# A change to a kernel

A Trainium2 kernel in raw Bass for eight cores. Each change is traced through the code before it is run; then its result is given, and at the end why.

## The inputs

From the reference program:

~~~python
kernel_name = 'mk_seq_preln_d1_jaxref_r4_5c32e5'
_drawn_inputs = setup_inputs
def setup_inputs(seed: int=0):
    np.random.seed(seed)
    _w = jnp.asarray
    def _L0_attn_setup():
        import jax, jax.numpy as jnp
        import numpy as np
        B, T, D, C = (4, 2048, 256, 64)
        key = jax.random.key(seed)
        k1, k2, k3 = jax.random.split(key, 3)
        out = jax.random.normal(k1, (B, T, D), jnp.float32)
        W_write = jax.random.normal(k2, (D, D), jnp.float32) / np.float32(np.sqrt(D))
        W_read = jax.random.normal(k3, (D, D), jnp.float32) / np.float32(np.sqrt(D))
        decay = jnp.float32(4.6)
        log_alpha = jnp.log(jnp.float32(0.03))
        return {'out': out, 'W_write': W_write, 'W_read': W_read, 'decay': decay, 'log_alpha': log_alpha}
    _L0_attn_in = _L0_attn_setup()
    def _L0_ffn_setup():
        import jax, jax.numpy as jnp
        import numpy as np
        HID = 256
        INTER = 1024
        RDIM = 128
        HEADS = 4
        NUM_EXPERTS = 4096
        NUM_KEYS = 128
        TOPK = 8
        B, T = (2, 512)
        key = jax.random.key(seed)
        ks = jax.random.split(key, 8)
        s = lambda fan_in: 1.0 / np.sqrt(fan_in)
        return {'hidden_states': jax.random.normal(ks[0], (B, T, HID), jnp.float32), 'Wq': jax.random.normal(ks[1], (HEADS * RDIM, HID), jnp.float32) * s(HID), 'keys': jax.random.normal(ks[2], (HEADS, NUM_KEYS, 2, RDIM // 2), jnp.float32) * s(RDIM // 2), 'down_embed': jax.random.normal(ks[3], (NUM_EXPERTS, HID), jnp.float32) * 0.02, 'up_embed': jax.random.normal(ks[4], (NUM_EXPERTS, HID), jnp.float32) * 0.02, 'Wg': jax.random.normal(ks[5], (INTER, HID), jnp.float32) * s(HID), 'Wu': jax.random.normal(ks[6], (INTER, HID), jnp.float32) * s(HID), 'Wd': jax.random.normal(ks[7], (HID, INTER), jnp.float32) * s(INTER)}
    _L0_ffn_in = _L0_ffn_setup()
    _d = {'L0_attn_out': _L0_attn_in['out'], 'L0_attn_W_write': _L0_attn_in['W_write'], 'L0_attn_W_read': _L0_attn_in['W_read'], 'L0_attn_decay': _L0_attn_in['decay'], 'L0_attn_log_alpha': _L0_attn_in['log_alpha'], 'L0_ffn_Wq': _L0_ffn_in['Wq'], 'L0_ffn_keys': _L0_ffn_in['keys'], 'L0_ffn_down_embed': _L0_ffn_in['down_embed'], 'L0_ffn_up_embed': _L0_ffn_in['up_embed'], 'L0_ffn_Wg': _L0_ffn_in['Wg'], 'L0_ffn_Wu': _L0_ffn_in['Wu'], 'L0_ffn_Wd': _L0_ffn_in['Wd']}
    _x0 = _d['L0_attn_out']
    _d['L0_attn_out'] = jax.random.normal(jax.random.fold_in(jax.random.key(seed), 1), (8, 512, 256), dtype=_x0.dtype)
    del _x0
    return _d
def setup_inputs(seed=0):
    import zlib
    import numpy as np
    out = dict(_drawn_inputs(seed))
    spreads = {}
    factors = {'L0_ffn_Wq': 8.0, 'L0_ffn_keys': 8.0, 'L0_ffn_down_embed': 8.0, 'L0_ffn_up_embed': 8.0}
    for name, (base, spread) in spreads.items():
        noise = np.random.default_rng([zlib.crc32(name.encode()), seed]).standard_normal(out[name].shape)
        drawn = base * np.exp(spread * noise) if base else spread * noise
        out[name] = jnp.asarray(drawn.astype(out[name].dtype))
    for name, factor in factors.items():
        out[name] = (out[name] * factor).astype(out[name].dtype)
    return out
~~~

## The kernel

This version passes the check below. Parts that the changes do not touch are left out, as marked.

~~~python
from contextlib import ExitStack
import concourse.bass as bass
from concourse import mybir
ALU = mybir.AluOpType
ACT = mybir.ActivationFunctionType
F32, F16, BF16, I32, U32 = mybir.dt.float32, mybir.dt.float16, mybir.dt.bfloat16, mybir.dt.int32, mybir.dt.uint32
AX_X = mybir.AxisListType.X
NCORES = 8
P = 128
T, D = 512, 256
NQ = T // P
KC = D // P
INTER = 1024
NIC = INTER // P
HEADS, NK, TOPK, HALF = 4, 128, 8, 64
PICKS = HEADS * TOPK
NE = 4096
NI = NE // P
EPS = 1e-5
X_SCALE = 2.0 ** 10
W_SCALE = 2.0 ** 14
P_SCALE = 2.0 ** 12
HALVES = ((0, 0), (0, 1), (1, 0))
EXPONENT = 0x7F800000
PIECE = 1024
NPIECE = 2 * KC * NE // PIECE
NDOWN = NPIECE // 2
BLOCKS = NI // NDOWN
NCHUNK = 4
CHUNK = P // NCHUNK
BUILD = CHUNK // 2
# ... lines 32 to 37 left out
def dense_kernel(nc, x, wwrite, wreadT, scalars, wq, keys, down, up, wg, wu, wd,
                 ident_d, diffs_d, causal_d, iota_d, rank_d, out):
    ctx = ExitStack()
    with ctx:
# ... lines 42 to 44 left out
        def sem(name):
            if name not in sems:
                sems[name] = ctx.enter_context(nc.semaphore(name))
            return sems[name]
        class Region:
            def __init__(self, whole, start=0):
                self.whole, self.at = whole, start
            def take(self, n, dt=F32):
                words = n if dt in (F32, I32, U32) else n // 2
                v = self.whole[:, self.at:self.at + words]
                self.at += words
                assert self.at <= self.whole.shape[1], self.at
                return v if dt == F32 else v.bitcast(dt)
        embs = sbuf("embs", NPIECE * PIECE)
        raw_emb = embs[:, :]
        parts = embs[:, :].bitcast(F16).rearrange("p (m s c) -> p m s c", m=NPIECE, s=2)
        def down_w(s, k, i):
            at = k * BLOCKS * P + (i % BLOCKS) * P
            return parts[:, i // BLOCKS, s, at:at + P]
# ... lines 64 to 69 left out
        def up_w(s, i):
            at = (i % BLOCKS) * D
# ... lines 72 to 80 left out
        x2n = a.take(NQ * D).rearrange("p (q d) -> p q d", q=NQ)
        g_s = embs[:, 0:NDOWN * PIECE].bitcast(F16).rearrange("p (n i s t) -> p n s i t", n=2, s=2, i=NI)
        zone = sbuf("zone", NI * T)
        silu_z = zone[:, :].rearrange("p (i t) -> p i t", i=NI)
# ... lines 85 to 91 stand in the diff
        ww_sb = e.take(KC * D).rearrange("p (k d) -> p k d", k=KC)
# ... lines 93 to 102 stand in the diff
        sim = s.take(NQ * 8 * NK).rearrange("p (q g k) -> p q g k", q=NQ, g=8)
        s = Region(one_hot)
# ... lines 105 to 110 left out
            return b_sb[:, n].rearrange("p (b j r) -> p b j r", b=BUILD // LANES, r=LANES)[:, g // LANES, :, g % LANES]
# ... lines 112 to 119 stand in the diff
        P_LATE = s.at
        p_late = [s.take(NI // 2 * QUARTER * NQ).rearrange("p (i t) -> p i t", i=NI // 2) for _ in range(4)]
# ... lines 122 to 129 left out
        x2s = s.take(2 * KC * T, F16).rearrange("p (s k t) -> p s k t", s=2, k=KC)
        x1 = s.take(NQ * D).rearrange("p (q d) -> p q d", q=NQ)
        p_late += [x1[:, 2 * n:2 * n + 2].rearrange("p q d -> p (q d)").rearrange("p (i t) -> p i t", i=NI // 2) for n in range(2)]
        hit_p = small[:, s.at:s.at + PER_GROUP].bitcast(F16).rearrange("p (n s b i r) -> p n s b i r", n=2, s=2, b=BUILD // A_LANES, r=A_LANES)
        top = s.take(2 * NQ * HEADS * TOPK).rearrange("p (g q h k) -> p g q h k", g=2, q=NQ, h=HEADS)
        topi = s.take(2 * NQ * HEADS * TOPK, U32).rearrange("p (g q h k) -> p g q h k", g=2, q=NQ, h=HEADS)
# ... lines 136 to 144 stand in the diff
        table = s.take(3 * NQ * PICKS).rearrange("p (n c) -> p n c", n=3)
        tab16 = s.take(4 * P, F16).rearrange("p (n t) -> p n t", n=4)
# ... lines 147 to 151 left out
        rank = s.take(TOPK)
# ... lines 153 to 157 left out
        def bank(n, count=1):
            return psum[:, 512 * n:512 * (n + count)]
        PAIR = (0, 4, 6, 2)
        SCORE_BANK = (4, 5, 0, 1)
        FOLD_BANK = (6, 7, 0, 1)
# ... lines 163 to 172 stand in the diff
        mx, mxr, pw, rp, ws = (10 * n for n in range(5))
        SIM_OUT, GATE_IN, H_SCALE, MLP_OUT, Z_IN0, Z_IN, PROB, EXP_OUT = range(50, 58)
        DEC, LA, NEG, POS, NAB, EXPN, LNN, LOGG, ALPHA, EPSILON = range(60, 70)
        SQUARES = 72
        UNUSED = 80
        def weight_parts(m):
# ... lines 179 to 192 stand in the diff
        ITEMS += [(0, n, range(NI // 2 + h * NI // 4, NI // 2 + (h + 1) * NI // 4)) for h in range(2) for n in range(4)]
        ITEMS += [(1, n, range(0, NI)) for n in (2, 3)] + [(1, n, range(NI // 2, NI)) for n in (0, 1)]
# ... lines 195 to 200 left out
        def g_full(k):
            n = len(ITEMS[k][2]) * QUARTER * NQ
            if n < PIECE:
                at = k % 4 * PIECE // 2
# ... lines 205 to 237 left out
                sp.dma_start(dst, src).then_inc(sem("const_in"), 16)
# ... lines 239 to 260 left out
        def _(pe):
            def three(dst, stat, mov, ks=KC):
                n = 0
                for k in range(ks):
                    for s, m in HALVES:
                        last = pe.matmul(dst, stat(s, k), mov(m, k), start=(n == 0), stop=(n == 3 * ks - 1))
                        n += 1
                return last
# ... lines 269 to 306 left out
            def summed(dst, src, done):
                pe.matmul(dst, ones, src, start=True, stop=True).then_inc(sem(done), 1)
            pe.wait_ge(sem("squares"), 1)
# ... lines 310 to 319 left out
            def reads(n):
                pe.wait_ge(sem("v_out"), n + 1)
                for q in (2 * n, 2 * n + 1):
                    pe.wait_ge(sem("att"), q + 1)
                    for s in range(q + 1):
                        last = pe.matmul(bank(4 + n)[:, (q % 2) * D:(q % 2 + 1) * D], att[s][:, (q - s) * P:(q - s + 1) * P],
                                         v_sb[:, s, :], start=(s == 0), stop=(s == q))
# ... lines 327 to 333 stand in the diff
                for s, m in HALVES:
                    if (s, m) == (1, 0):
                        pe.wait_ge(sem("x2_lo"), KC * (q // 2 + 1))
# ... lines 337 to 341 left out
            reads(0)
# ... lines 343 to 374 stand in the diff
                    pe.wait_ge(sem("mlp_free"), c - 3)
# ... lines 376 to 398 stand in the diff
                pe.wait_ge(sem("indices"), 1)
# ... lines 400 to 403 left out
            def scatter(n):
                pe.wait_ge(sem(f"a_in{n // 2 % 2}"), 16 * NQ * (n // 4 + 1))
                pe.wait_ge(sem("b_built"), n // 2 + 1)
# ... lines 407 to 413 stand in the diff
                        pe.wait_ge(sem("p_late"), n - 1)
# ... lines 415 to 434 left out
            for i in range(NI):
                z(i)
                if i == DOWN_SUM_AFTER:
                    pe.wait_ge(sem("squared"), 1)
                    pe.wait_ge(sem("mlp_free"), NIC)
                    summed(bank(TABLE_SUM_BANK)[:, 0:1], col(mx + DN), "e_summed")
                if i == UP_SUM_AFTER:
                    pe.wait_ge(sem("upw_squared"), 1)
                    pe.wait_ge(sem("dn_scales"), 2)
                    summed(bank(TABLE_SUM_BANK)[:, 1:2], col(mx + UP), "e_summed")
                if i == TABLES_AFTER:
                    tables()
                if i in DOWN_AFTER:
                    mlp_down(DOWN_AFTER.index(i))
                for n, at in enumerate(SCATTER_AFTER):
                    if i == at:
                        scatter(n)
            pe.wait_ge(sem("z_out"), NI - 1)
# ... lines 453 to 461 left out
        def _(act):
            def copy(dst, src, scale=1.0):
                return act.activation(dst, src, ACT.Copy, scale=scale)
            def load_table(func, n):
                act.activation(col(UNUSED + n), col(EPSILON), func).then_inc(sem("table_loaded"), 1)
            def root_of_variance(norm, n):
                tiles = slice(0, NQ) if norm == "ln1" else slice(2 * n, 2 * n + 2)
                act.wait_ge(sem(norm + "_var"), n + 1)
                act.activation(std[:, tiles], mv[:, tiles, 1], ACT.Sqrt, bias=col(EPSILON)).then_inc(sem(norm + "_std"), 1)
            def normalised(norm, n, dst, src, tiles, done):
                act.wait_ge(sem(norm + "_scale"), n + 1)
                for q in tiles:
                    last = act.activation(dst[:, q], src[:, q], ACT.Identity, bias=shift[:, q:q + 1], scale=r1[:, q:q + 1])
                last.then_inc(sem(done), 1)
# ... lines 476 to 491 left out
                    act.wait_ge(sem("squares"), n)
                act.activation(squared[n][:, 0:src.shape[1]], src, ACT.Square, accum_out=into).then_inc(sem("squares"), 1)
# ... lines 494 to 499 left out
            raw_up = raw_gu[:, KC * INTER:]
# ... lines 501 to 505 left out
            def kf_hi(n):
                act.wait_ge(sem("kf_full"), n + 1)
                copy(kf_s[:, 0, n // 2, n % 2 * 512:(n % 2 + 1) * 512], bank(FOLD_BANK[n]), col(ws + KF)).then_inc(sem("kf_hi"), 1)
            def x2_hi(half):
                act.wait_ge(sem("t2_full"), half + 1)
                copy(x2s[:, 0].rearrange("p k (t q) -> p k q t", q=NQ)[:, :, 2 * half:2 * half + 2],
                     bank(2 + half).rearrange("p (k q t) -> p k q t", k=KC, q=2), X_SCALE).then_inc(sem("x2_hi"), 1)
            def table_squares(n):
                act.wait_ge(sem(f"dn_in{n}" if n < 4 else f"upw_in{n - 4}"), 16)
                squares(3 + n, raw_emb[:, n * LOOK:(n + 1) * LOOK], col(SQUARES + n) if n else col(mx + DN0))
            root_of_variance("ln2", 0)
            act.wait_ge(sem("kf_scales"), 1)
# ... lines 518 to 544 stand in the diff
                    act.wait_ge(sem("mlp_free"), c - 1)
                act.activation(gate[:, c % 2], bank(PAIR[c % 4]), ACT.Silu, scale=col(GATE_IN)).then_inc(sem("gate"), 1)
            def h_hi(c):
                act.wait_ge(sem("mlp_free"), c + 1)
                copy(h_s[:, 0, c], h32[:, c % 3]).then_inc(sem("h_hi"), 1)
            def emb_hi(m):
                act.wait_ge(sem("dn_scales"), 1 if m < 2 else 2)
                if m >= NSCALED:
                    act.wait_ge(sem("emb_lo"), m - NSCALED + 1)
                copy(scaled[:, m % NSCALED], raw_emb[:, m * PIECE:(m + 1) * PIECE], col(ws + (DN0 if m < 2 else DN))).then_inc(sem("dn_scaled"), 1)
                act.wait_ge(sem("dn_scaled"), m + 1)
                copy(parts[:, m, 0], scaled[:, m % NSCALED]).then_inc(sem("emb_hi"), 1)
            def up_hi_piece(m):
                if m == 0:
                    act.wait_ge(sem("upw_scales"), 1)
                    act.wait_ge(sem("emb_lo"), NDOWN - 2)
                if m >= 2:
                    act.wait_ge(sem("up_piece_lo"), m - 1)
                at = (NDOWN + m) * PIECE
# ... lines 564 to 570 stand in the diff
                    act.wait_ge(sem("perm_in"), 16 * NCHUNK * NQ)
                copy(p_late[n], bank(4 + 2 * (n % 2), 2).rearrange("p (t i) -> p i t", i=NI)[:, NI // 2:]).then_inc(sem("p_late"), 1)
            def g_hi(k):
                act.wait_ge(sem("g32"), k + 1)
                if k == 0:
                    act.wait_ge(sem("z_full"), NI // 2)
                if k == 4:
                    act.wait_ge(sem("z_full"), 3 * NI // 4)
                if k == WHOLE:
                    act.wait_ge(sem("z_full"), NI)
                if ITEMS[k][0] >= 2:
                    act.wait_ge(sem("up"), ITEMS[k][0] - 1)
# ... lines 583 to 604 stand in the diff
                    act.wait_ge(sem("tab_full"), 1)
# ... lines 606 to 612 stand in the diff
                    load_table(ACT.Silu, 4)
                for n, at in enumerate(UP_SQUARES_AFTER):
# ... lines 615 to 625 left out
        def _(dve):
            def chained(name):
                count = [0]
                def link(ins):
                    count[0] += 1
                    ins.then_inc(sem(name), 1)
                    dve.wait_ge(sem(name), count[0])
                return link
            def split(dst, src, scale, hi):
                return dve.scalar_tensor_tensor(dst, src, scale, hi, ALU.mult, ALU.subtract)
            def step_past():
                dve.sem_inc(sem("dve_steps"), 1)
            def moments(src, tiles):
# ... lines 639 to 650 stand in the diff
                link(dve.reciprocal(r0[:, part], std[:, part]))
                link(dve.tensor_tensor(step[:, part], r0[:, part], r0[:, part], ALU.mult))
# ... lines 653 to 655 left out
            def normalise(dst, src, tiles, done):
                for q in tiles:
                    last = dve.tensor_scalar(dst[:, q], src[:, q], mv[:, q, 0:1], r1[:, q:q + 1], ALU.subtract, ALU.mult)
                last.then_inc(sem(done), 1)
            def largest(n, v, done):
                dve.tensor_reduce(col(n), v, AX_X, ALU.max, apply_absolute_value=True).then_inc(sem(done), 1)
# ... lines 662 to 670 left out
            def root_scales(first, n, link, total):
                for run in root_scale_steps(first, n, total):
                    link(run())
# ... lines 674 to 682 left out
            for q in range(NQ):
                if q % 2 == 0:
                    dve.wait_ge(sem(f"x_in{q // 2}"), 16)
                moments(xin, (q,)).then_inc(sem("ln1_stats"), 1)
            for q in range(NQ - 1):
# ... lines 688 to 694 stand in the diff
            dve.wait_ge(sem("scal_chain"), 1)
# ... lines 696 to 726 left out
            dve.tensor_scalar(col(ws + KF), col(rp + KF), W_SCALE, None, ALU.mult).then_inc(sem("kf_scales"), 1)
            dve.wait_ge(sem("gate_in"), 16)
            largest(mx + WG, raw_gu[:, 0:KC * INTER], "w_max")
            dve.wait_ge(sem("w_max"), 1)
# ... lines 731 to 739 stand in the diff
                for k in range(KC):
                    hi, lo = (x2s[:, m, k].rearrange("p (t q) -> p q t", q=NQ)[:, 2 * half:2 * half + 2] for m in range(2))
                    split(lo, bank(2 + half)[:, 2 * k * P:2 * (k + 1) * P].rearrange("p (q t) -> p q t", q=2), X_SCALE,
                          hi).then_inc(sem("x2_lo"), 1)
            dve.wait_ge(sem("xsum"), 1)
            def after_attention(n):
                dve.wait_ge(sem("r_full"), n + 1)
# ... lines 747 to 778 stand in the diff
# ... lines 779 to 784 left out
                dve.tensor_tensor(comb, top[:, 0, q, :, :].unsqueeze(3).to_broadcast([P, HEADS, 8, 8]),
                                  top[:, 1, q, :, :].unsqueeze(2).to_broadcast([P, HEADS, 8, 8]), ALU.add).then_inc(sem("top_chain"), 1)
            def top8_pairs(q):
                dve.wait_ge(sem("top_chain"), 4 * q + 1)
                step_past()
# ... lines 790 to 795 stand in the diff
# ... lines 796 to 803 left out
            def hidden(c):
                dve.wait_ge(sem("gate"), c + 1)
                if c >= 3:
                    dve.wait_ge(sem("h_lo"), c - 2)
                dve.scalar_tensor_tensor(h32[:, c % 3], bank(PAIR[c % 4] + 1), col(H_SCALE), gate[:, c % 2],
# ... lines 809 to 839 stand in the diff
                e3 = esub.rearrange("p (g k) -> p g k", k=8)
                link(dve.tensor_reduce(esum, e3, AX_X, ALU.add))
                link(dve.reciprocal(esum, esum))
                dve.tensor_tensor(table[:, 2, :].rearrange("p (g k) -> p g k", k=8), e3,
                                  esum.unsqueeze(2).to_broadcast([P, NQ * HEADS, 8]), ALU.mult).then_inc(sem("probs"), 1)
            def add_mlp(half):
# ... lines 846 to 852 stand in the diff
# ... lines 853 to 859 left out
                def by_token(m, lanes, count):
                    part = tab16[:, m, t0:t0 + BUILD].rearrange("p (b r) -> p b r", r=lanes)
# ... lines 862 to 866 left out
                    dve.wait_ge(sem("tab_lo"), 1)
# ... lines 868 to 885 left out
                    dve.wait_ge(sem("z_out"), NI // 2)
                if k == THIRD:
                    dve.wait_ge(sem("z_out"), 3 * NI // 4)
                if k == LAST_CUT:
                    dve.wait_ge(sem("z_out"), NI)
                if k == WHOLE:
                    dve.wait_ge(sem("emb_lo"), NDOWN)
# ... lines 893 to 906 left out
            def up_lo_piece(m):
                dve.wait_ge(sem("up_piece_hi"), m + 1)
                at = (NDOWN + m) * PIECE
                split(up_piece(1, m), raw_emb[:, at:at + PIECE], col(ws + UP), up_piece(0, m)).then_inc(sem("up_piece_lo"), 1)
            def finish(c):
                dve.wait_ge(sem("up"), c + 1)
                if c == 0:
                    dve.wait_ge(sem("x1_mlp"), 2)
                dve.scalar_tensor_tensor(xperm[:, c], bank(UP_BANK[c % 2])[:, 0:D], col(EXP_OUT), xperm[:, c],
# ... lines 916 to 981 stand in the diff
            product(3)
# ... lines 983 to 986 left out
# ... lines 987 to 992 stand in the diff
# ... lines 993 to 1020 left out
        def _(pool):
            pool.wait_ge(sem("xhat_first"), 1)
            pool.wait_ge(sem("xhat_second"), 1)
            pool.tensor_tensor(xin, xin, xhat, ALU.add).then_inc(sem("xsum"), 1)
            pool.wait_ge(sem("causal_in"), 16)
            pool.wait_ge(sem("decay_exp"), 1)
# ... lines 1027 to 1037 stand in the diff
                pool.wait_ge(sem("emb_hi"), m + 1)
                pool.tensor_tensor(parts[:, m, 1], scaled[:, m % NSCALED], parts[:, m, 0], ALU.subtract).then_inc(sem("emb_lo"), 1)
# ... lines 1040 to 1065 stand in the diff
    import numpy as np
# ... lines 1067 to 1107 left out
~~~

## The check

Each version is built for the chip and then run in the instruction-level simulator with its race detector on. The run must end, and the outputs must be finite and agree with the reference within bounds. A version can fail by a data race, a semaphore race, a deadlock, NaN or inf, wrong values, a read of memory that it has not written, or a refusal by the build. The simulator fills memory that was never written with NaN and refuses most reads of bytes that still belong to an earlier tile. The race detector takes semaphore waits and drains, with what follows from them, as order. Queue order serves between TensorE's matmuls and transposes, except in the row-tile case below; on another engine it does not order a compute instruction's write after an earlier compute instruction's read, whatever the distance. It also counts as data races, when nothing orders them, two engines on one PSUM bank and 32-partition quadrant, reads included; two matmuls from different row tiles of one tiling mode into one bank and quadrant; and two Pool instructions in which different Q7 cores both read or both write the same 16 partitions, the cores being counted from each operand's start partition. A wait on an engine's compute instruction covers its earlier compute instructions. Most reads of SBUF or PSUM bytes last written under another tensor's name are refused, padding included.

## Change 1, to the kernel above

~~~diff
--- before.py
+++ after.py
@@ -85,7 +85,7 @@
         s = Region(zone)
         raw_gu = s.take(2 * KC * INTER)
         raw_wd = s.take(NIC * D)
-        BLOCKS_RAW = s.at // T
+        BLOCKS_RAW, BLOCKS_MLP = s.at // T, 20
         e = Region(zone, s.at)
         wq_sb = e.take(4 * D).rearrange("p (g d) -> p g d", g=4)
         keys_sb = e.take(4 * NK).rearrange("p (g k) -> p g k", g=4)
@@ -93,10 +93,11 @@
         wr_sb = e.take(KC * D).rearrange("p (k d) -> p k d", k=KC)
         diffs = e.take(T, F16)
         causal = e.take(P, F16)
+        gate = s.take(2 * T).rearrange("p (n t) -> p n t", n=2)
+        h32 = s.take(3 * T).rearrange("p (n t) -> p n t", n=3)
+        s = Region(zone, BLOCKS_MLP * T)
         h_s = s.take(2 * NIC * T, F16).rearrange("p (s c t) -> p s c t", s=2, c=NIC)
         wd_s = s.take(2 * NIC * D, F16).rearrange("p (s c d) -> p s c d", s=2, c=NIC)
-        gate = s.take(2 * T).rearrange("p (n t) -> p n t", n=2)
-        h32 = s.take(3 * T).rearrange("p (n t) -> p n t", n=3)
         one_hot = sbuf("one_hot", 6144)
         s = Region(one_hot)
         kf_s = s.take(2 * KC * 2 * HEADS * NK, F16).rearrange("p (s k n) -> p s k n", s=2, k=KC)
@@ -112,8 +113,7 @@
         late = sbuf("late", 5 * KC * INTER // 2)
         wgu_s = late[:, 0:4 * KC * INTER // 2].bitcast(F16).rearrange("p (s g k n) -> p s g k n", s=2, g=2, k=KC)
         s = Region(late)
-        hit = [s.take(NQ * PICKS * 8, F16).rearrange("p (g k r) -> p g k r", k=8, r=8) for _ in range(2)]
-        hit_key = [s.take(NQ * PICKS * 8, F16).rearrange("p (g k r) -> p g k r", k=8, r=8) for _ in range(2)]
+        hit, hit_key = (s.take(2 * NQ * PICKS * 8, F16).rearrange("p (m k r) -> p m k r", k=8, r=8) for _ in range(2))
         s = Region(late)
         g32 = s.take(2 * QUARTER * P)
         xperm = s.take(NCHUNK * D).rearrange("p (c d) -> p c d", c=NCHUNK)
@@ -136,9 +136,9 @@
         comb = s.take(HEADS * 64).rearrange("p (h a b) -> p h a b", h=HEADS, a=TOPK)
         best = s.take(NQ * PICKS).rearrange("p (q h k) -> p q h k", q=NQ, h=HEADS)
         besti = s.take(NQ * PICKS, U32)
-        rank_of = [s.take(NQ * PICKS, U32) for _ in range(2)]
-        pick = [v.bitcast(F32) for v in rank_of]
-        topf = s.take(2 * NQ * HEADS * TOPK).rearrange("p (g c r) -> p g c r", g=2, r=8)
+        rank_of = s.take(2 * NQ * PICKS, U32).rearrange("p (n c) -> p n c", n=2)
+        pick = rank_of.bitcast(F32)
+        topf = s.take(2 * NQ * HEADS * TOPK, F16).rearrange("p (m r) -> p m r", r=8)
         past = s.take(NQ * PICKS)
         esub = s.take(NQ * PICKS)
         esum = s.take(NQ * HEADS)
@@ -163,10 +163,12 @@
         WARM_UP = 25
         LATE_BUILDS = 5
         UP_BANK = (2, 3)
-        DOWN_BANK = 6
-        TABLE_BANK = 4
-        KEY_SUM_BANK, W_SUM_BANK, TABLE_SUM_BANK = 6, 3, 3
+        DOWN_BANK = (6, 3)
+        TABLE_BANK = 5
+        KEY_SUM_BANK, W_SUM_BANK, TABLE_SUM_BANK = 6, 2, 3
         Z_BANKS = 3
+        def z_bank(i):
+            return bank((0, 1, 4 if i < 2 * BLOCKS else 2)[i % Z_BANKS])
         def col(n, k=1):
             return scal[:, n:n + k]
         KF, WG, WU, WD_, DN0, DN, UP, WQ, KEY = range(9)
@@ -179,14 +181,14 @@
             return (kf_s[:, m].rearrange("p k n -> p (k n)"), wgu_s[:, m, 0].rearrange("p k n -> p (k n)"),
                     wgu_s[:, m, 1].rearrange("p k n -> p (k n)"), wd_s[:, m].rearrange("p c d -> p (c d)"))
         LOOK = NDOWN * PIECE // 4
-        DOWN_AFTER, TABLES_AFTER = (3, 7), 7
-        DOWN_SUM_AFTER, UP_SUM_AFTER = 1, 13
-        UP_PIECE_AFTER = (16, 18, 21, 24, 27, 29, 30, 31)
-        SCATTER_AFTER = (9, 11, 19, 20, 23, 24, 28, 30)
+        DOWN_AFTER, TABLES_AFTER = (7, 19), 10
+        DOWN_SUM_AFTER, UP_SUM_AFTER = 1, 17
+        UP_PIECE_AFTER = (19, 20, 21, 24, 27, 29, 30, 31)
+        SCATTER_AFTER = (15, 15, 18, 20, 23, 24, 28, 30)
         SCATTERS_AFTER_UP = (0, 0, 0, 2)
-        EXP_AFTER = 3
-        DOWN_PIECE_AFTER = (0, 2, 3, 7, 9, 11, 13)
-        UP_SQUARES_AFTER = (7, 7, 9)
+        EXP_AFTER = 6
+        DOWN_PIECE_AFTER = (1, 4, 9, 11, 15, 18)
+        UP_SQUARES_AFTER = (10, 12)
         KEEP_AFTER = (17, 18, 21, 22, 26, 27)
         EARLY = 6
         ITEMS = [(n // 4, n % 4, range(0, NI // 2)) for n in range(EARLY)]
@@ -327,7 +329,8 @@
                 last.then_inc(sem("r_full"), 1)
             def second_transpose(half):
                 pe.wait_ge(sem("x2n_first"), half + 1)
-                pe.wait_ge(sem("x2n_second"), half + 1)
+                if half == 0:
+                    pe.wait_ge(sem("x2n_second"), 1)
                 transposed(bank(2 + half), x2n, half, "t2_full")
             def similarities(q, n):
                 pe.wait_ge(sem("x2_hi"), q // 2 + 1)
@@ -343,32 +346,27 @@
             pe.wait_ge(sem("key_in"), 16)
             pe.wait_ge(sem("key_sums"), 1)
             fold_keys(0)
+            reads(1)
             pe.wait_ge(sem("att"), NQ)
             fold_keys(1)
             second_transpose(0)
-            reads(1)
             pe.wait_ge(sem("kf_lo"), KC)
             similarities(0, 0)
+            similarities(1, 0)
+            second_transpose(1)
             pe.wait_ge(sem("kf_lo"), 2 * KC)
             pe.wait_ge(sem("x1"), 2)
             similarities(0, 1)
-            similarities(1, 0)
             pe.wait_ge(sem("w_max"), 2)
-            pe.wait_ge(sem("squares"), 3)
-            summed(bank(W_SUM_BANK)[:, 0:3], col(mx + WG, 3), "w_summed")
+            pe.wait_ge(sem("squares"), 4)
+            summed(bank(W_SUM_BANK)[:, 0:4], col(mx + WG, 4), "w_summed")
             similarities(1, 1)
+            similarities(2, 0)
+            similarities(2, 1)
             pe.wait_ge(sem("w_sums"), 1)
-            second_transpose(1)
-            for q in range(2, NQ):
-                for n in range(2):
-                    similarities(q, n)
+            similarities(3, 0)
+            similarities(3, 1)
             for c in range(NIC):
-                if c == 2:
-                    pe.wait_ge(sem("squares"), 4)
-                    pe.wait_ge(sem("sim_out"), 8)
-                    summed(bank(PAIR[3] + 1)[:, 0:1], col(mx + DN0), "dn0_summed")
-                if c == 3:
-                    pe.wait_ge(sem("dn_scales"), 1)
                 if c < 4:
                     pe.wait_ge(sem("sim_out"), 2 * c + 2)
                 else:
@@ -376,23 +374,25 @@
                 for g in range(2):
                     if c == 0:
                         pe.wait_ge(sem(("gate_lo", "up_lo")[g]), 1)
-                    if c == NIC // 2:
-                        pe.wait_ge(sem("up_lo"), 2)
                     last = three(bank(PAIR[c % 4] + g), lambda s, k: wgu_s[:, s, g, k, c * P:(c + 1) * P],
                                  lambda s, k: x2s[:, s, k])
                 last.then_inc(sem("gu_full"), 1)
             def z(i):
                 if i < Z_BANKS:
-                    pe.wait_ge(sem("mlp_free"), (5, 8)[i // 2])
+                    pe.wait_ge(sem("mlp_free"), (5, 6)[i // 2])
                 else:
                     pe.wait_ge(sem("z_out"), i - Z_BANKS + 1)
+                if i == 2 * BLOCKS:
+                    pe.wait_ge(sem("mlp_free"), NIC)
                 pe.wait_ge(sem("emb_lo"), i // BLOCKS + 1)
-                three(bank(i % Z_BANKS), lambda s, k: down_w(s, k, i), lambda s, k: x2s[:, s, k]).then_inc(sem("z_full"), 1)
+                three(z_bank(i), lambda s, k: down_w(s, k, i), lambda s, k: x2s[:, s, k]).then_inc(sem("z_full"), 1)
             def mlp_down(half):
                 pe.wait_ge(sem("h_lo"), NIC)
                 pe.wait_ge(sem("down_lo"), 1)
+                if half == 1:
+                    pe.wait_ge(sem("upw_scales"), 1)
                 for n in (2 * half, 2 * half + 1):
-                    last = three(bank(DOWN_BANK + half)[:, (n % 2) * D:(n % 2 + 1) * D], lambda s, c: h_s[:, s, c, n * P:(n + 1) * P],
+                    last = three(bank(DOWN_BANK[half])[:, (n % 2) * D:(n % 2 + 1) * D], lambda s, c: h_s[:, s, c, n * P:(n + 1) * P],
                                  lambda s, c: wd_s[:, s, c, :], ks=NIC)
                 last.then_inc(sem("down_full"), 1)
             def tables():
@@ -407,7 +407,7 @@
                 if n == 0:
                     pe.wait_ge(sem("tab_lo"), 1)
                 elif n == 1:
-                    pe.wait_ge(sem("x1_mlp"), 2)
+                    pe.wait_ge(sem("x1_mlp"), 1)
                 else:
                     pe.wait_ge(sem("p_used"), n - 1)
                     if n - 2 < EARLY:
@@ -518,27 +518,25 @@
             kf_hi(0)
             normalised("ln2", 0, x2n, x1, (1,), "x2n_second")
             kf_hi(2)
+            kf_hi(1)
             x2_hi(0)
-            kf_hi(1)
+            root_of_variance("ln2", 1)
             kf_hi(3)
             act.wait_ge(sem("wd_in"), 16)
             squares(2, raw_wd, col(mx + WD_))
-            root_of_variance("ln2", 1)
-            load_table(ACT.Silu, 3)
-            normalised("ln2", 1, x2n, x1, (3,), "x2n_second")
+            table_squares(0)
+            x2_hi(1)
             def sim_out(q):
                 for n in range(2):
                     act.wait_ge(sem("sim_full"), 2 * q + n + 1)
                     copy(sim[:, q, 4 * n:4 * n + 4].rearrange("p g k -> p (g k)"), bank(PAIR[q] + n),
                          col(SIM_OUT)).then_inc(sem("sim_out"), 1)
-            sim_out(0)
-            x2_hi(1)
             act.wait_ge(sem("w_scales"), 1)
             copy(gate_hi, raw_gu[:, 0:KC * INTER], col(ws + WG)).then_inc(sem("gate_hi"), 1)
-            act.wait_ge(sem("up_scaled"), 1)
-            copy(up_hi, raw_up).then_inc(sem("up_hi"), 1)
+            copy(up_hi, raw_up, col(ws + WU)).then_inc(sem("up_hi"), 1)
+            sim_out(0)
             sim_out(1)
-            table_squares(0)
+            load_table(ACT.Silu, 3)
             def silu_gate(c):
                 act.wait_ge(sem("gu_full"), c + 1)
                 if c >= 2:
@@ -564,7 +562,7 @@
                 copy(up_piece(0, m), raw_emb[:, at:at + PIECE], col(ws + UP)).then_inc(sem("up_piece_hi"), 1)
             def silu_of(i):
                 act.wait_ge(sem("z_full"), i + 1)
-                act.activation(silu_z[:, i], bank(i % Z_BANKS), ACT.Silu, scale=col(Z_IN0 if i < 2 * BLOCKS else Z_IN)).then_inc(sem("z_out"), 1)
+                act.activation(silu_z[:, i], z_bank(i), ACT.Silu, scale=col(Z_IN0 if i < 2 * BLOCKS else Z_IN)).then_inc(sem("z_out"), 1)
             def keep_late(n):
                 act.wait_ge(sem("p_used"), n + 1)
                 if n == 4:
@@ -583,22 +581,28 @@
                 copy(g_part(0, k), g_full(k)).then_inc(sem("g_hi"), 1)
             sim_out(2)
             sim_out(3)
+            silu_gate(0)
             act.wait_ge(sem("down_scaled"), 1)
             copy(down_hi, raw_wd).then_inc(sem("down_hi"), 1)
-            silu_gate(0)
-            for c in range(1, NIC):
+            silu_gate(1)
+            emb_hi(0)
+            table_squares(1)
+            for c in range(2, NIC):
+                h_hi(c - 2)
                 silu_gate(c)
-                h_hi(c - 1)
-                if c in (1, 3, 5):
+                if c in (3, 5):
                     table_squares((c + 1) // 2)
-                if c == 2:
-                    emb_hi(0)
+                if c == 4:
+                    emb_hi(1)
+            h_hi(NIC - 2)
             h_hi(NIC - 1)
             act.wait_ge(sem("gate_lo"), 1)
-            act.wait_ge(sem("up_lo"), 2)
+            act.wait_ge(sem("up_lo"), 1)
             act.wait_ge(sem("down_lo"), 1)
             for i in range(NI):
                 if i == BLOCKS_RAW:
+                    act.wait_ge(sem("h_lo"), NIC)
+                if i == BLOCKS_MLP:
                     act.wait_ge(sem("down_full"), 2)
                 silu_of(i)
                 if i == TABLES_AFTER:
@@ -606,7 +610,7 @@
                     copy(tab16[:, 0:2], bank(TABLE_BANK)[:, 0:2 * P].rearrange("p (n t) -> p n t", n=2)).then_inc(sem("tab_ij"), 1)
                     copy(tab16[:, 2], bank(TABLE_BANK)[:, 2 * P:3 * P], P_SCALE).then_inc(sem("tab_hi"), 1)
                 if i in DOWN_PIECE_AFTER:
-                    emb_hi(1 + DOWN_PIECE_AFTER.index(i))
+                    emb_hi(2 + DOWN_PIECE_AFTER.index(i))
                 if i == EXP_AFTER:
                     act.wait_ge(sem("esub"), 1)
                     act.activation(esub, esub, ACT.Exp).then_inc(sem("exped"), 1)
@@ -639,12 +643,13 @@
                 for q in tiles:
                     last = dve.bn_stats(stats[:, q], src[:, q])
                 return last
-            def norm_scale(norm, n, tiles, link, left):
-                part = slice(tiles[0], tiles[-1] + 1)
+            def variances(norm, left):
                 step_past()
                 for q in left:
                     last = dve.bn_aggr(mv[:, q], stats[:, q])
                 last.then_inc(sem(norm + "_var"), 1)
+            def norm_scale(norm, n, tiles, link):
+                part = slice(tiles[0], tiles[-1] + 1)
                 dve.wait_ge(sem(norm + "_var"), n + 1)
                 link(dve.tensor_scalar(half_var[:, part], mv[:, part, 1], EPS, -0.5, ALU.add, ALU.mult))
                 dve.wait_ge(sem(norm + "_std"), n + 1)
@@ -688,7 +693,8 @@
                 dve.wait_ge(sem("ln1_stats"), q + 1)
                 aggregate(q)
             dve.wait_ge(sem("ln1_stats"), NQ)
-            norm_scale("ln1", 0, range(NQ), chained("ln1_chain"), (3,))
+            variances("ln1", (3,))
+            norm_scale("ln1", 0, range(NQ), chained("ln1_chain"))
             normalise(xhat, xin, (0, 1), "xhat_first")
             dve.wait_ge(sem("scal_in"), 16)
             dve.tensor_scalar(col(NEG), col(DEC), -1.0, None, ALU.mult).then_inc(sem("scal_chain"), 1)
@@ -731,9 +737,10 @@
             dve.tensor_tensor(col(mx + WG), col(mx + WG), col(mx + WG), ALU.mult).then_inc(sem("w_max"), 1)
             kf_hi, gate_hi, up_hi, down_hi = weight_parts(0)
             kf_lo, gate_lo, up_lo, down_lo = weight_parts(1)
+            KF_ORDER = (0, 2, 1, 3)
             def kf_low(n):
                 at = slice(n % 2 * 512, (n % 2 + 1) * 512)
-                dve.wait_ge(sem("kf_hi"), n + 1)
+                dve.wait_ge(sem("kf_hi"), KF_ORDER.index(n) + 1)
                 split(kf_s[:, 1, n // 2, at], bank(FOLD_BANK[n]), col(ws + KF), kf_s[:, 0, n // 2, at]).then_inc(sem("kf_lo"), 1)
             def x2_low(half):
                 dve.wait_ge(sem("x2_hi"), half + 1)
@@ -747,32 +754,35 @@
                 dve.tensor_tensor(x1[:, 2 * n:2 * n + 2].rearrange("p q d -> p (q d)"), bank(4 + n),
                                   xin[:, 2 * n:2 * n + 2].rearrange("p q d -> p (q d)"), ALU.add).then_inc(sem("x1"), 1)
                 dve.wait_ge(sem("x1"), n + 1)
-            def second_norm(n):
-                link = chained(f"ln2_chain{n}")
-                link(moments(x1, (2 * n, 2 * n + 1)))
-                norm_scale("ln2", n, (2 * n, 2 * n + 1), link, (2 * n, 2 * n + 1))
-                normalise(x2n, x1, (2 * n,), "x2n_first")
             after_attention(0)
-            second_norm(0)
+            link = chained("ln2_chain0")
+            link(moments(x1, (0, 1)))
+            variances("ln2", (0, 1))
+            norm_scale("ln2", 0, (0, 1), link)
+            normalise(x2n, x1, (0,), "x2n_first")
             kf_low(0)
             kf_low(2)
+            after_attention(1)
+            link = chained("ln2_chain1")
+            link(moments(x1, (2, 3)))
+            variances("ln2", (2, 3))
             x2_low(0)
+            norm_scale("ln2", 1, (2, 3), link)
+            normalise(x2n, x1, (2, 3), "x2n_first")
             kf_low(1)
             kf_low(3)
-            after_attention(1)
-            second_norm(1)
             link = chained("w_chain")
             dve.wait_ge(sem("w_summed"), 1)
-            link(dve.tensor_copy(col(mxr + WG, 3), bank(W_SUM_BANK)[:, 0:3]))
+            link(dve.tensor_copy(col(mxr + WG, 4), bank(W_SUM_BANK)[:, 0:4]))
             dve.sem_inc(sem("w_sums"), 1)
-            root_scales(WG, 3, link, col(mxr + WG, 3))
+            root_scales(WG, 4, link, col(mxr + WG, 4))
+            dve.sem_inc(sem("w_scales"), 1)
+            x2_low(1)
             link(dve.tensor_scalar(col(GATE_IN), col(pw + WG), 1.0 / (X_SCALE * W_SCALE), None, ALU.mult))
             link(dve.tensor_scalar(col(H_SCALE), col(rp + WG), 1.0 / (8 * X_SCALE * W_SCALE), None, ALU.mult))
-            dve.sem_inc(sem("w_scales"), 1)
-            x2_low(1)
+            link(dve.tensor_scalar(col(Z_IN0), col(pw + DN0), 1.0 / (X_SCALE * W_SCALE), None, ALU.mult))
+            dve.sem_inc(sem("dn_scales"), 1)
             raw_up = raw_gu[:, KC * INTER:]
-            dve.tensor_scalar(raw_up, raw_up, col(ws + WU), None, ALU.mult).then_inc(sem("up_scaled"), 1)
-            dve.tensor_scalar(raw_wd, raw_wd, col(ws + WD_), None, ALU.mult).then_inc(sem("down_scaled"), 1)
             def top8_halves(q):
                 dve.wait_ge(sem("sim_out"), 2 * q + 2)
                 if q:
@@ -790,6 +800,7 @@
                 for g in range(8):
                     last = dve.max_index(topi[:, g // 4, q, g % 4], top[:, g // 4, q, g % 4], sim[:, q, g])
                 last.then_inc(sem("top_chain"), 1)
+            def top8_best(q):
                 dve.wait_ge(sem("top_chain"), 4 * q + 2)
                 step_past()
                 for h in range(HEADS):
@@ -809,31 +820,33 @@
                                          ALU.mult, ALU.mult).then_inc(sem("mlp_free"), 1)
             def ranks():
                 dve.wait_ge(sem("topped"), NQ)
-                dve.tensor_scalar(rank_of[0], besti, 3, None, ALU.logical_shift_right)
-                dve.tensor_scalar(rank_of[1], besti, 7, None, ALU.bitwise_and).then_inc(sem("ranks"), 1)
-                dve.wait_ge(sem("ranks"), 1)
-                dve.wait_ge(sem("const_in"), 32)
-                for g in range(2):
-                    dve.tensor_tensor(hit[g], rank_of[g].rearrange("p (g k) -> p g k", k=8).unsqueeze(3).to_broadcast([P, NQ * HEADS, 8, 8]),
-                                      rank.unsqueeze(1).unsqueeze(1).to_broadcast([P, NQ * HEADS, 8, 8]),
-                                      ALU.is_equal).then_inc(sem("hit"), 1)
-                dve.tensor_copy(topf, topi.rearrange("p g q h r -> p g (q h) r")).then_inc(sem("hit"), 1)
                 bq = best.rearrange("p q h k -> p (q h) k")
                 dve.tensor_tensor(esub.rearrange("p (g k) -> p g k", k=8), bq, bq[:, :, 0:1].to_broadcast([P, NQ * HEADS, 8]),
                                   ALU.subtract).then_inc(sem("esub"), 1)
+                dve.tensor_scalar(rank_of[:, 0], besti, 3, None, ALU.logical_shift_right)
+                dve.tensor_scalar(rank_of[:, 1], besti, 7, None, ALU.bitwise_and).then_inc(sem("ranks"), 1)
+                dve.tensor_copy(topf, topi.rearrange("p g q h r -> p (g q h) r")).then_inc(sem("hit"), 1)
             def select():
-                dve.wait_ge(sem("hit"), 3)
-                dve.tensor_tensor(hit_key[0], hit[0], topf[:, 0].unsqueeze(2).to_broadcast([P, NQ * HEADS, 8, 8]), ALU.mult).then_inc(sem("first_keys"), 1)
-                dve.wait_ge(sem("first_keys"), 1)
-                dve.tensor_reduce(pick[0].rearrange("p (g k) -> p g k", k=8), hit_key[0], AX_X, ALU.add).then_inc(sem("picks"), 1)
-                dve.wait_ge(sem("second_keys"), 1)
-                dve.tensor_reduce(pick[1].rearrange("p (g k) -> p g k", k=8), hit_key[1], AX_X, ALU.add).then_inc(sem("picks"), 1)
+                m = 2 * NQ * HEADS
+                dve.wait_ge(sem("ranks"), 1)
+                dve.wait_ge(sem("const_in"), 32)
+                dve.tensor_tensor(hit, rank_of.rearrange("p n (g k) -> p (n g) k", k=8).unsqueeze(3).to_broadcast([P, m, 8, 8]),
+                                  rank.unsqueeze(1).unsqueeze(1).to_broadcast([P, m, 8, 8]), ALU.is_equal).then_inc(sem("hit"), 1)
+                dve.wait_ge(sem("hit"), 2)
+                dve.tensor_tensor(hit_key, hit, topf.unsqueeze(2).to_broadcast([P, m, 8, 8]), ALU.mult).then_inc(sem("hit_keys"), 1)
+                dve.wait_ge(sem("hit_keys"), 1)
+                dve.tensor_tensor(hit[:, :, :, 0:4], hit_key[:, :, :, 0:4], hit_key[:, :, :, 4:8], ALU.add).then_inc(sem("hit_keys"), 1)
+                dve.wait_ge(sem("hit_keys"), 2)
+                dve.tensor_tensor(hit_key[:, :, :, 0:2], hit[:, :, :, 0:2], hit[:, :, :, 2:4], ALU.add).then_inc(sem("hit_keys"), 1)
+                dve.wait_ge(sem("hit_keys"), 3)
+                dve.tensor_tensor(pick.rearrange("p n (g k) -> p (n g) k", k=8), hit_key[:, :, :, 0], hit_key[:, :, :, 1],
+                                  ALU.add).then_inc(sem("picks"), 1)
             def indices():
-                dve.wait_ge(sem("picks"), 2)
-                dve.tensor_scalar(past, pick[0], float(NI), float(P - 1), ALU.is_ge, ALU.mult).then_inc(sem("past"), 1)
-                dve.tensor_scalar(table[:, 0], pick[0], float(NI - 1), None, ALU.min)
+                dve.wait_ge(sem("picks"), 1)
+                dve.tensor_scalar(past, pick[:, 0], float(NI), float(P - 1), ALU.is_ge, ALU.mult).then_inc(sem("past"), 1)
+                dve.tensor_scalar(table[:, 0], pick[:, 0], float(NI - 1), None, ALU.min)
                 dve.wait_ge(sem("past"), 1)
-                dve.tensor_tensor(table[:, 1], pick[1], past, ALU.max).then_inc(sem("indices"), 1)
+                dve.tensor_tensor(table[:, 1], pick[:, 1], past, ALU.max).then_inc(sem("indices"), 1)
             def softmax():
                 link = chained("softmax_chain")
                 dve.wait_ge(sem("exped"), 1)
@@ -846,7 +859,7 @@
                 dve.wait_ge(sem("down_full"), half + 1)
                 dve.wait_ge(sem("perm_in"), 16 * NCHUNK * NQ)
                 for n in (2 * half, 2 * half + 1):
-                    last = dve.scalar_tensor_tensor(xperm[:, n], bank(DOWN_BANK + half)[:, (n % 2) * D:(n % 2 + 1) * D], col(MLP_OUT),
+                    last = dve.scalar_tensor_tensor(xperm[:, n], bank(DOWN_BANK[half])[:, (n % 2) * D:(n % 2 + 1) * D], col(MLP_OUT),
                                                     xperm[:, n], ALU.mult, ALU.add)
                 last.then_inc(sem("x1_mlp"), 1)
             def build(n):
@@ -916,66 +929,68 @@
                                          ALU.mult, ALU.add).then_inc(sem("fin"), 1)
             dve.wait_ge(sem("gate_hi"), 1)
             split(gate_lo, raw_gu[:, 0:KC * INTER], col(ws + WG), gate_hi).then_inc(sem("gate_lo"), 1)
+            dve.wait_ge(sem("up_hi"), 1)
+            split(up_lo, raw_up, col(ws + WU), up_hi).then_inc(sem("up_lo"), 1)
             top8_halves(0)
+            dve.tensor_scalar(raw_wd, raw_wd, col(ws + WD_), None, ALU.mult).then_inc(sem("down_scaled"), 1)
             top8_pairs(0)
-            link = chained("dn0_chain")
-            dve.wait_ge(sem("dn0_summed"), 1)
-            root_scales(DN0, 1, link, bank(PAIR[3] + 1)[:, 0:1])
-            link(dve.tensor_scalar(col(Z_IN0), col(pw + DN0), 1.0 / (X_SCALE * W_SCALE), None, ALU.mult))
-            dve.sem_inc(sem("dn_scales"), 1)
+            top8_best(0)
+            hidden(0)
             top8_halves(1)
-            hidden(0)
+            hidden(1)
             top8_pairs(1)
-            hidden(1)
+            hidden(2)
+            top8_best(1)
+            hidden(3)
             top8_halves(2)
-            hidden(2)
+            hidden(4)
+            hidden(5)
             top8_pairs(2)
-            hidden(3)
-            hidden(4)
+            top8_best(2)
+            hidden(6)
             top8_halves(3)
-            hidden(5)
-            hidden(6)
+            hidden(7)
+            top8_pairs(3)
+            top8_best(3)
             dve.wait_ge(sem("squares"), 7)
             dve.tensor_copy(col(SQUARES), col(mx + DN0)).then_inc(sem("first_quarter"), 1)
+            ranks()
             dve.wait_ge(sem("first_quarter"), 1)
             dve.tensor_reduce(col(mx + DN), col(SQUARES, 4), AX_X, ALU.add).then_inc(sem("squared"), 1)
-            hidden(7)
-            top8_pairs(3)
+            select()
+            softmax()
+            indices()
             link = chained("dn_chain")
             dve.wait_ge(sem("e_summed"), 1)
             root_scales(DN, 1, link, bank(TABLE_SUM_BANK)[:, 0:1])
             link(dve.tensor_scalar(col(Z_IN), col(pw + DN), 1.0 / (X_SCALE * W_SCALE), None, ALU.mult))
             link(dve.tensor_scalar(col(PROB), col(rp + DN), 16 / P_SCALE, None, ALU.mult))
             dve.sem_inc(sem("dn_scales"), 1)
-            ranks()
-            select()
+            dve.wait_ge(sem("tab_hi"), 1)
+            split(tab16[:, 3], bank(TABLE_BANK)[:, 2 * P:3 * P], P_SCALE, tab16[:, 2]).then_inc(sem("tab_lo"), 1)
+            build(0)
             link = chained("w2_chain")
             link(dve.tensor_tensor(col(MLP_OUT), col(pw + WG), col(pw + WU), ALU.mult))
             link(dve.scalar_tensor_tensor(col(MLP_OUT), col(MLP_OUT), 8 / W_SCALE, col(pw + WD_), ALU.mult, ALU.mult))
-            softmax()
-            indices()
-            dve.wait_ge(sem("upw_in3"), 16)
-            largest(SQUARES + 7, raw_emb[:, (NDOWN * PIECE + 3 * LOOK):], "up_largest")
-            dve.wait_ge(sem("tab_hi"), 1)
-            split(tab16[:, 3], bank(TABLE_BANK)[:, 2 * P:3 * P], P_SCALE, tab16[:, 2]).then_inc(sem("tab_lo"), 1)
-            build(0)
             add_mlp(0)
-            add_mlp(1)
             build(1)
-            dve.wait_ge(sem("up_largest"), 1)
-            dve.tensor_tensor(col(SQUARES + 7), col(SQUARES + 7), col(SQUARES + 7), ALU.mult).then_inc(sem("up_largest"), 1)
+            for n in (2, 3):
+                dve.wait_ge(sem(f"upw_in{n}"), 16)
+                largest(SQUARES + 4 + n, raw_emb[:, NDOWN * PIECE + n * LOOK:NDOWN * PIECE + (n + 1) * LOOK], "up_largest")
             dve.wait_ge(sem("up_largest"), 2)
-            dve.wait_ge(sem("squares"), 10)
+            dve.tensor_tensor(col(SQUARES + 6, 2), col(SQUARES + 6, 2), col(SQUARES + 6, 2), ALU.mult).then_inc(sem("up_largest"), 1)
+            dve.wait_ge(sem("up_largest"), 3)
+            dve.wait_ge(sem("squares"), 9)
             dve.tensor_reduce(col(mx + UP), col(SQUARES + 4, 4), AX_X, ALU.add).then_inc(sem("upw_squared"), 1)
+            build(2)
+            product(0)
+            product(1)
             link = chained("upw_chain")
             dve.wait_ge(sem("e_summed"), 2)
             root_scales(UP, 1, link, bank(TABLE_SUM_BANK)[:, 1:2])
             link(dve.tensor_scalar(col(EXP_OUT), col(pw + DN), 1.0 / 16, None, ALU.mult))
             link(dve.scalar_tensor_tensor(col(EXP_OUT), col(EXP_OUT), 1.0 / W_SCALE, col(pw + UP), ALU.mult, ALU.mult))
             dve.sem_inc(sem("upw_scales"), 1)
-            build(2)
-            product(0)
-            product(1)
             up_lo_piece(0)
             product(2)
             g_lo(0)
@@ -987,6 +1002,7 @@
             product(4)
             g_lo(3)
             product(5)
+            add_mlp(1)
             up_lo_piece(2)
             build(4)
             up_lo_piece(3)
@@ -1027,11 +1043,6 @@
             pool.tensor_tensor(decay_tab[:, 0:P], decay_tab[:, 0:P], causal, ALU.mult).then_inc(sem("decay_tab"), 1)
             kf_hi, gate_hi, up_hi, down_hi = weight_parts(0)
             kf_lo, gate_lo, up_lo, down_lo = weight_parts(1)
-            pool.wait_ge(sem("up_hi"), 1)
-            for n in range(2):
-                lo, raw, hi = (v.rearrange("p (k n) -> p k n", k=KC)[:, :, n * INTER // 2:(n + 1) * INTER // 2]
-                               for v in (up_lo, raw_gu[:, KC * INTER:], up_hi))
-                pool.tensor_tensor(lo, raw, hi, ALU.subtract).then_inc(sem("up_lo"), 1)
             pool.wait_ge(sem("down_hi"), 1)
             pool.tensor_tensor(down_lo, raw_wd, down_hi, ALU.subtract).then_inc(sem("down_lo"), 1)
             def emb_lo(m):
@@ -1040,26 +1051,21 @@
             def h_lo(c):
                 pool.wait_ge(sem("h_hi"), c + 1)
                 pool.tensor_tensor(h_s[:, 1, c], h32[:, c % 3], h_s[:, 0, c], ALU.subtract).then_inc(sem("h_lo"), 1)
-            def select():
-                pool.wait_ge(sem("hit"), 3)
-                pool.tensor_tensor(hit_key[1], hit[1], topf[:, 1].unsqueeze(2).to_broadcast([P, NQ * HEADS, 8, 8]), ALU.mult).then_inc(sem("second_keys"), 1)
             def zero_rows(n):
                 pool.wait_ge(sem("sim_full") if n == 0 else sem("topped"), 8 if n == 0 else 2)
                 pool.memset(one_hot[:, n * ROW_WORDS:(n + 1) * ROW_WORDS], 0.0).then_inc(sem("a_zero"), 1)
+            emb_lo(0)
             for c in range(NIC):
                 h_lo(c)
-                if c == 2:
-                    emb_lo(0)
                 if c == 0:
                     zero_rows(0)
-            emb_lo(1)
-            zero_rows(1)
-            select()
+                if c == 2:
+                    emb_lo(1)
+                if c == 4:
+                    zero_rows(1)
             emb_lo(2)
-            emb_lo(3)
-            emb_lo(4)
-            emb_lo(5)
-            for m in range(6, NDOWN):
+            pool.wait_ge(sem("indices"), 1)
+            for m in range(3, NDOWN):
                 emb_lo(m)
 def kernel(L0_attn_out, L0_attn_W_write, L0_attn_W_read, L0_attn_decay, L0_attn_log_alpha, L0_ffn_Wq,
            L0_ffn_keys, L0_ffn_down_embed, L0_ffn_up_embed, L0_ffn_Wg, L0_ffn_Wu, L0_ffn_Wd):
~~~

### Trace

1. Hunks in order.
 - Zone: `gate` and `h32` move to follow `raw_wd`; `h_s` and `wd_s` move to `BLOCKS_MLP * T`.
 - Selection buffers: `hit`, `hit_key`, `rank_of`, `pick`, `topf` merge into single tensors.
 - Banks: `DOWN_BANK` (6, 3), `TABLE_BANK` 5, `W_SUM_BANK` 2, new `z_bank`.
 - Schedule constants: `DOWN_AFTER`, `TABLES_AFTER`, `SCATTER_AFTER`, `EXP_AFTER` 3 to 6, `DOWN_PIECE_AFTER` now (1, 4, 9, 11, 15, 18).
 - PE: `reads(1)` earlier, similarities reordered, one sum over four columns, `dn0_summed` removed, new waits in `z` and `mlp_down`.
 - ACT: `kf_hi` order 0, 2, 1, 3; unscaled up copy replaced; `emb_hi(0)` and `emb_hi(1)` before the z loop, the rest from 2.
 - DVE: `variances` split out, `Z_IN0` and the first `dn_scales` in the weight chain, `up_lo` on DVE, top-8 split, `select` all on DVE, `softmax` and `indices` before the second `dn_scales`.
 - Pool: up and select work removed, embedding pieces reordered, a wait on `indices`.

2. Zone space. `raw_gu` is 4096 words and `raw_wd` 2048, so `BLOCKS_RAW` = 6144/512 = 12. `gate` is 6144..7168 and `h32` 7168..8704. `h_s` is 10240..14336 and `wd_s` 14336..16384. The zone is 32*512 = 16384 words, so `assert self.at <= self.whole.shape[1]` holds with nothing spare.

3. Does `silu_z` overwrite live bytes? Blocks 12..16 cover `gate` and `h32`. ACT at i = 12 waits `h_lo` >= 8, after Pool's last read of `h32`; that chain passes `h_hi`, hence `mlp_free`, hence the reads of `gate`. Blocks 20..31 cover `h_s` and `wd_s`, and ACT waits `down_full` >= 2 there. For these blocks it is closed by those two waits.

4. Does `gate` overwrite `wq_sb` too early? `silu_gate(0)` waits `gu_full`, which PE posts after its folds and after `pe.wait_ge(sem("squares"), 4)`. PE's reads and the counted ACT squares are therefore behind it. `h32` lies over keys and attention weights and is written after the `gate` wait, so the same chain covers it.

5. PSUM through the early PE block. `similarities(1, 0)` now precedes the `x1` >= 2 wait and writes bank 4. `second_transpose(0)` has already waited `x2n_first` 1, and DVE's read of bank 4 in `after_attention(0)` comes before that. The weight sum writes bank 2 after `similarities(0, 0)` waited `x2_lo` >= 2, so both x2 reads of bank 2 are over. `similarities(3, 0)` returns to bank 2 after `w_sums`. These close.

6. `z_bank`: `NDOWN` = 8, `BLOCKS` = 4. Trips 0, 1, 2 use banks 0, 1, 4; trips 3, 4, 5 the same; trip 8 uses bank 2. `z(0)` waits `mlp_free` 5 (pair 0-1 of c = 4), `z(2)` waits 6 (pair 4-5 of c = 5), and `z(8)` waits 8 (pair 2-3 of c = 7). Trip 11 waits `z_out` 9, which covers bank 2's reader of trip 8. Scatter 0 enters banks 4-5 behind `tab_lo` and, through `z(8)`, `z_out` 6. Scatter 1 enters 6-7 behind `x1_mlp` 1. All are ordered.

7. Early semaphore counts. `kf_low(n)` waits `KF_ORDER.index(n) + 1`: n = 0, 2, 1, 3 give 1, 2, 3, 4, matching ACT's order. `x2n_second` is posted once and waited once, while `normalise(x2n, x1, (2, 3), "x2n_first")` supplies the second half. DVE waits for `ln2_std` 2, which ACT posts after `x2_hi(0)`; this needs only `t2_full` 1. No cycle appears here.

8. MLP loop across ACT, DVE and Pool. ACT runs `silu_gate(1)`, then `emb_hi(0)` with `dn_scales` 1, already posted by the weight chain. Pool takes `emb_lo(0)`, then `h_lo(0)`. `hidden(3)` needs `h_lo` 1 and `hidden(7)` needs `h_lo` 5. Pool's `emb_lo(1)` after c = 2 needs `emb_hi` 2, issued by ACT at c = 4. `silu_gate(4)` needs `mlp_free` 3, so `hidden(0..2)`, none of which depends on `emb_lo(1)`. `zero_rows(1)` needs `topped` 2, and `top8_best(1)` precedes `hidden(3)`. This part proceeds.

9. ACT's z loop by hand.
 - i = 0: `silu_of(0)`; nothing else in the printed lists.
 - i = 1: `silu_of(1)`, then `if i in DOWN_PIECE_AFTER: emb_hi(2 + DOWN_PIECE_AFTER.index(i))`, which is `emb_hi(2)`.
 - Its first line is `act.wait_ge(sem("dn_scales"), 1 if m < 2 else 2)`; for m = 2 it needs the value 2.
 - `EXP_AFTER` is 6, so the only printed increment of `exped` stands five trips later in ACT's queue.

10. Who posts the second `dn_scales`? The first is in the weight chain after `Z_IN0`. The second is in the `dn_chain` block after `PROB`. Before it the new DVE order is `ranks()`, the reduction posting `squared`, `select()`, `softmax()`, `indices()`, then `link = chained("dn_chain")`. `softmax` opens with `dve.wait_ge(sem("exped"), 1)`.

11. Can DVE pass `softmax` without ACT reaching trip 6? `exped` comes from `act.activation(esub, esub, ACT.Exp).then_inc(sem("exped"), 1)` under `if i == EXP_AFTER`. ACT executes its instruction stream in order, and the Trainium skill's PSUM page calls ScalarE's and VectorE's queues strict FIFO. ACT cannot reach the Exp while stopped at `emb_hi(2)`, and DVE cannot reach the second `dn_scales` while stopped in `softmax`. The cycle is ACT at `dn_scales` >= 2, DVE at `exped` >= 1.

12. Was it so before? The old DVE order posted the second `dn_scales` before `ranks()`, `select()` and `softmax()`, so `emb_hi(2)` at old trip 2 was satisfied before Exp at trip 3. The move of `softmax` ahead of `dn_chain` creates the cycle; with (1, ...) against 6 it cannot open.

13. Consequences on the others. Pool stops in `emb_lo(2)` waiting `emb_hi` 3. PE waits for `z_out` 3 at `z(4)`... correction: `z(4)` needs `z_out` 4 - 3 + 1 = 2, which `silu_of(1)` supplies; `z(5)` needs 3 and stops. Neither engine posts `exped` or `dn_scales`.

14. Remaining places, briefly. In `select` the three half-adds chain through `hit_keys` 1, 2, 3, and eight entries reduce to four, two, one; the operands are SBUF fp16 with fp32 output, finite. `mlp_down(1)` waits `upw_scales` before reusing bank 3, after DVE's sum reads. The lines inside `product` and the `up` stage are partly left out, but they lie beyond the stall.

15. Weighing: the deadlock is independent of timing, because both waits and their sole printed increments are fixed in program order. No earlier race or illegal operand came out of the printed lines. The forecast is that the run stops with ACT and DVE waiting on each other.

Verdict before the run: it deadlocks (chance of passing: 3 in 100).

### Result

The version deadlocked.

~~~text
DeadlockException: Deadlock detected!
simulate(): machine quiescent with 23 timeline(s) still parked — deadlock:
  core 0 I-1667: parked on SemWait { wait: SyncWait { sync_type: semaphore, id: 179, ant_name: Some("dn_scales"), wait_mode: sem_ge_imm, wait_value: Some(2), wait_reg: None }, receive_overhead_ns: 8 }
  core 0 I-2209: parked on SemWait { wait: SyncWait { sync_type: semaphore, id: 213, ant_name: Some("exped"), wait_mode: sem_ge_imm, wait_value: Some(1), wait_reg: None }, receive_overhead_ns: 7 }
[cut]
~~~

## Trying a fix

Steps 9 to 12 found this fault. In the message, I-1667 waits for `dn_scales` 2, which is ACT in `emb_hi(2)` after trip 1; I-2209 waits for `exped` 1, which is DVE in `softmax`. `EXP_AFTER = 6` must come before that piece's trip. The rest is cut.

~~~diff
--- before.py
+++ after.py
@@ -187,5 +187,5 @@
         SCATTER_AFTER = (15, 15, 18, 20, 23, 24, 28, 30)
         SCATTERS_AFTER_UP = (0, 0, 0, 2)
-        EXP_AFTER = 6
+        EXP_AFTER = 0
         DOWN_PIECE_AFTER = (1, 4, 9, 11, 15, 18)
         UP_SQUARES_AFTER = (10, 12)
~~~

At trip 0 ACT needs only `esub`, which `ranks()` posts after `squares` 7 and `topped` 4, all earlier in ACT's stream. `exped` then frees `softmax` and `indices`, PE's sum after trip 1 frees `dn_chain`, and `emb_hi(2)` gets its 2. Pool's wait for `indices` clears too. No count or space changes. The main risk is a race or a second stall in the rebuilt later schedule, where `build`, `product` and scatter are partly left out. Chance of passing: 77 in 100.

The patched version passed the check.

The pass confirms that the early Exp breaks the wait cycle, and it shows no race in the rebuilt schedule; the patched version was not run on a chip. The patch cures the fault. ACT now waits for `esub` before trips 1 to 6. "must come before that piece's trip" is too strong: posting the second `dn_scales` before `softmax()` also breaks this cycle. In "all earlier in ACT's stream", `topped` is DVE's post.

## Why change 1 failed

The rule is that each engine's stream runs in order, so a wait blocks every later post of that engine; here each of the two posts stood behind the wait for the other. In the kernel before the change, `dn_chain` preceded `ranks()` and `softmax()`, so the second `dn_scales` did not depend on Exp.

A chip would be harmed (not run): the Trainium skill gives ScalarE and VectorE strict FIFO queues and names unsatisfiable semaphore waits as a cause of hangs.

The trace in hindsight. The forecast was right; steps 9 to 12 decided it.

Step 7, "this needs only `t2_full` 1": the post of `ln2_std` 2 also waits `ln2_var` 2 in `root_of_variance`, which DVE posts before `x2_low(0)`, so its no-cycle conclusion stands. Step 15, "their sole printed increments": `dn_scales` has two printed increments; the value 2 hangs on the second.

Step 1 counts `topf` among the merged buffers; it was one tensor before, and only its dtype and shape change.

Step 13 corrected its own count: `z(4)` needs `z_out` 2 and `z(5)` needs 3. Step 6's scatter banks are printed only in the read by `keep_late`, and step 8's increment of `topped` stands in left-out lines. Step 14's "with fp32 output" holds only for the last half-add, into `pick`; the first two write the fp16 tensors `hit` and `hit_key`. The trace named no second fault, and none showed in the run of the patched version, which bears out the zone, bank and selection checks.

To carry over. When a block that posts a semaphore is moved past a wait on another engine, check whether that engine must take the moved post before it can make the one awaited; here `dn_scales` 2 against `exped`. When the awaited instruction is moved earlier instead, check its own inputs too, as with `esub` before the Exp at trip 0.
